# A change to a kernel

A Trainium2 kernel in Tile for eight cores. Each change is traced through the code before it is run; then its result is given, and at the end why.

## The inputs

From the reference program:

~~~python
kernel_name = 'mk_adj_ffn_d1_adj_r2_f66cbe'
~~~

The reference program's inputs, by name, type and shape, before any split over the cores:

~~~text
x: bfloat16 [4096, 128]
adj: bfloat16 [4096, 4096]
L0_gnn_x2: bfloat16 [4096, 128]
L0_gnn_eps1: bfloat16 [1]
L0_gnn_eps2: bfloat16 [1]
L0_gnn_W1: bfloat16 [3, 128, 128]
L0_gnn_b1: bfloat16 [3, 128]
L0_gnn_W2: bfloat16 [3, 128, 128]
L0_gnn_b2: bfloat16 [3, 128]
L0_gnn_Wm: bfloat16 [128, 256]
L0_gnn_bm: bfloat16 [128]
L0_ffn_sW1: bfloat16 [128, 128]
L0_ffn_sb1: bfloat16 [128]
L0_ffn_sW2: bfloat16 [128, 128]
L0_ffn_sb2: bfloat16 [128]
L0_ffn_sW3: bfloat16 [128, 128]
L0_ffn_sb3: bfloat16 [128]
L0_ffn_eW1: bfloat16 [4, 128, 128]
L0_ffn_eb1: bfloat16 [4, 128]
L0_ffn_eW2: bfloat16 [4, 128, 64]
L0_ffn_eb2: bfloat16 [4, 64]
L0_ffn_eW3: bfloat16 [4, 64, 128]
L0_ffn_eb3: bfloat16 [4, 128]
L0_ffn_gW: bfloat16 [128, 4]
L0_ffn_gb: bfloat16 [4]
~~~

## The kernel

This version passes the check below.

~~~python
import concourse.bass as bass
import concourse.tile as tile
from concourse import mybir
from concourse.libnrt import (
    PhysicalAddress,
    get_dma_mask_from_physical,
    logical_to_physical_core_id,
)
BF = mybir.dt.bfloat16
F32 = mybir.dt.float32
AF = mybir.ActivationFunctionType
ALU = mybir.AluOpType
X = mybir.AxisListType.X
N, D, ROWS = 4096, 128, 512
EPS = 1e-5
NCH = 4
CW = N // 4 // NCH
C = CW // 32
GROUPS = [(0, 384), (384, 128)]
LOADS = [("a", 0, [0]), ("a", 0, [1]), ("a", 0, [2]), ("w",), ("a", 0, [3]), ("a", 1, [0, 1]), ("a", 1, [2, 3])]
TAILS = [(0, [0, 1, 2]), (1, [0])]
MERGED = False
BANKS = 5
ORDER = None
def input_shard_spec():
    return {"adj": (("core_a", "core_b", "hbm"), None)}
class Plan:
    LAT = {
        "PE": {"PE": 0.0, "DVE": 0.18, "ACT": 0.19, "POOL": 0.2},
        "DVE": {"PE": 0.19, "DVE": 0.13, "ACT": 0.17, "POOL": 0.15},
        "ACT": {"PE": 0.2, "DVE": 0.15, "ACT": 0.14, "POOL": 0.15},
        "POOL": {"PE": 0.15, "DVE": 0.15, "ACT": 0.15, "POOL": 0.1},
    }
    def __init__(self, banks):
        self.ops, self.banks = [], banks
    def add(self, engs, deps, fn, ps=(), at=0.0):
        ps = (ps,) if isinstance(ps, str) else tuple(ps)
        self.ops.append((engs, sorted({d for d in deps if d is not None}), fn, ps, at))
        return len(self.ops) - 1
    def order(self, scale=None, beta=0.15):
        ops, n = self.ops, len(self.ops)
        used = {}
        users, prio = [[] for _ in range(n)], [0.0] * n
        left = {}
        for i, op in enumerate(ops):
            for d in op[1]:
                users[d].append(i)
            for p in op[3]:
                if p[:2] != "px":
                    left[p] = left.get(p, 0) + 1
        for i in reversed(range(n)):
            prio[i] = min(ops[i][0].values()) + max([prio[u] + 0.18 for u in users[i]], default=0.0)
        if scale:
            prio = [p * f for p, f in zip(prio, scale)]
        live, spare, last = set(), [0.0] * self.banks, {}
        end, where, start = [None] * n, [None] * n, [None] * n
        clock = {"PE": 0.0, "DVE": 0.0, "ACT": 0.0, "POOL": 0.0}
        wait = [len(op[1]) for op in ops]
        rdy = {}
        def release(i):
            rdy[i] = {e: max([ops[i][4]] + [end[d] + self.LAT[where[d]][e] for d in ops[i][1]]) for e in ops[i][0]}
        for i in range(n):
            if not wait[i]:
                release(i)
        seq = []
        while rdy:
            best = None
            for i, times in rdy.items():
                engs, _, _, ps, _ = ops[i]
                new = [p for p in ps if p[:2] != "px" and p not in live]
                low = 0.0
                if new:
                    if len(new) > len(spare):
                        continue
                    low = sorted(spare)[len(new) - 1]
                for e, c in engs.items():
                    t = max(clock[e], low, times[e])
                    for p in ps:
                        if p in used and used[p][1] != e:
                            t = max(t, used[p][0] + self.LAT[used[p][1]][e])
                    key = (t + 0.5 * c * (len(engs) > 1) - beta * prio[i], i)
                    if best is None or key < best[0]:
                        best = (key, i, e, t, t + c)
            if best is None:
                return None
            _, i, e, t, f = best
            start[i], end[i], where[i] = t, f, e
            clock[e] = f
            for p in ops[i][3]:
                used[p] = (f, e)
                if p[:2] == "px":
                    continue
                if p not in live:
                    spare.remove(min(spare))
                    live.add(p)
                left[p] -= 1
                last[p] = max(last.get(p, 0.0), f + 0.15)
                if not left[p]:
                    live.discard(p)
                    spare.append(last[p])
            del rdy[i]
            seq.append(i)
            for u in users[i]:
                wait[u] -= 1
                if not wait[u]:
                    release(u)
        return (seq, where, start, end) if len(seq) == n else None
    def table(self, r):
        seq, where, start, end = r
        rank = {i: k for k, i in enumerate(seq)}
        rows, free = [], None
        self.adj = max(start[i] for i in self.last)
        for i in sorted(seq, key=lambda i: (start[i], rank[i])):
            if where[i] == "PE":
                if free is not None:
                    cols = int((start[i] - free - 0.06) * 0.6 / 0.000515) // 32 * 32
                    if cols > 0:
                        rows.append((cols, "F"))
                if self.adj <= start[i]:
                    free = end[i]
            rows.append((i, where[i]))
        return rows
    def emit(self, table, fill):
        import json, zlib, base64
        L = []
        for i, e in table or self.table(self.order()):
            if e == "F":
                fill(i)
                continue
            k = int(self.nc.get_next_instruction_name()[2:])
            self.ops[i][2](e); yield i
            L.append((i, e, k, int(self.nc.get_next_instruction_name()[2:])))
        z = base64.b85encode(zlib.compress(json.dumps([L, [[{k: round(v, 3) for k, v in o[0].items()},o[1],o[3],round(o[4],2),o[2].__code__.co_firstlineno-6] for o in self.ops]]).encode(), 9)).decode()
        for q in range(0, len(z), 800):
            print('DAG', q // 800, z[q:q+800])
def kernel(tc: tile.TileContext, ins: dict, outs: list) -> None:
    nc = tc.nc
    x, adj, x2 = ins["x"], ins["adj"], ins["L0_gnn_x2"]
    G = lambda n: ins["L0_gnn_" + n]
    F = lambda n: ins["L0_ffn_" + n]
    row1 = lambda ap: ap[:].rearrange("(a b) -> a b", a=1)
    flat2 = lambda ap: ap.rearrange("p a b -> p (a b)")
    out = outs[0]
    ET = mybir.EngineType
    with (
        tc.sbuf_pool(name="const", bufs=1) as cp,
        tc.sbuf_pool(name="big", bufs=1) as bp,
        tc.psum_pool(name="px", bufs=1) as ppx,
        tc.psum_pool(name="warm", bufs=1) as pw,
        tc.psum_pool(name="ps", bufs=BANKS) as pp,
        tc.manual_schedule(engines={ET.PE, ET.Activation, ET.DVE, ET.Pool, ET.SP}),
    ):
        from concourse.masks import make_identity
        nc.scalar.preload_act_table_set("natural_log_exp_and_others")
        clock = [1.3]
        def load(dst, src, kb, slow=1.0):
            nc.sync.dma_start(out=dst, in_=src)
            clock[0] += kb * slow / 330 * 1.024
            return clock[0] + 1.0
        xt, x2t, xat, x2at, raws = {}, {}, {}, {}, {}
        def load_y(i, y, name, tiles, at):
            tiles[i] = bp.tile([128, C, D], BF, name=f"{name}_{i}")
            src = y[:, :].rearrange("(g s j c) d -> s g j (c d)", g=4, s=NCH, c=C)[i]
            at[i] = load(tiles[i][:].rearrange("p c d -> p (c d)"), src, 256)
        def load_adj(gi, cis):
            base, M = GROUPS[gi]
            MT, W = M // 128, len(cis) * CW
            raw = bp.tile([128, MT * 4, W], BF, name=f"raw{gi}_{cis[0]}")
            for g in range(4):
                c0 = g * (N // 4) + cis[0] * CW
                if MT == 1:
                    src = adj[base : base + M, c0 : c0 + W].rearrange("(q mm b) c -> mm b q c", q=2, b=2)
                    dst = raw[g * 32 : (g + 1) * 32].rearrange("p (b q) c -> p b q c", b=2)
                else:
                    src = adj[base : base + M, c0 : c0 + W].rearrange("(q mm mt) c -> mm mt q c", q=4, mt=MT)
                    dst = raw[g * 32 : (g + 1) * 32].rearrange("p (mt q) c -> p mt q c", mt=MT)
                at = load(dst, src, 32 * MT * 4 * W * 2 / 1024)
            for j, ci in enumerate(cis):
                raws[(gi, ci)] = (raw, j, at)
        rows = cp.tile([1, D + 8], BF, name="rows")
        wc = cp.tile([128, 2, 3, D], BF, name="wc")
        wm = cp.tile([128, 2, D], BF, name="wm")
        wat = 0.0
        for item in LOADS:
            if item[0] == "w":
                for v, n in enumerate(("W1", "W2")):
                    load(wc[:, v].rearrange("p j d -> p (j d)"), G(n)[:, :, :].rearrange("i o d -> (i o d)").rearrange("(p f) -> p f", p=128), 96)
                load(rows[:, 0:D], row1(G("bm")), 0)
                load(rows[:, D : D + 4], row1(F("gb")), 0)
                wat = load(wm[:], G("Wm")[:, :].rearrange("o (c d) -> o c d", c=2), 64)
                clock[0] += 0.45
                continue
            _, gi, cis = item
            fresh = [ci for ci in cis if ci not in xt]
            for ci in fresh:
                load_y(ci, x, "x", xt, xat)
            load_adj(gi, cis)
            for ci in fresh:
                load_y(ci, x2, "x2", x2t, x2at)
        ident = cp.tile([128, 128], BF, name="ident")
        make_identity(nc, ident[:])
        brow = cp.tile([14, 128], BF, name="brow")
        nc.gpsimd.dma_start(out=brow[0:3], in_=G("b1")[:, :])
        nc.gpsimd.dma_start(out=brow[3:6], in_=G("b2")[:, :])
        nc.gpsimd.dma_start(out=brow[6:10], in_=F("eb1")[:, :])
        nc.gpsimd.dma_start(out=brow[10:11], in_=row1(F("sb1")))
        nc.gpsimd.dma_start(out=brow[11:13], in_=F("eb2")[:, :].rearrange("(a b) c -> a (b c)", b=2))
        nc.gpsimd.dma_start(out=brow[13:14], in_=row1(F("sb2")))
        nc.gpsimd.dma_start(out=rows[:, D + 4 : D + 5], in_=row1(G("eps1")))
        nc.gpsimd.dma_start(out=rows[:, D + 5 : D + 6], in_=row1(G("eps2")))
        gw = cp.tile([128, 4], BF, name="gw")
        load(gw[:], F("gW")[:, :], 10)
        sw = cp.tile([128, 3, 128], BF, name="sw")
        load(sw[:, 0], F("sW1")[:, :], 32, 1.8)
        ew1 = cp.tile([128, 4, 128], BF, name="ew1")
        l1at = load(ew1[:], F("eW1")[:, :, :].rearrange("e f h -> f e h"), 128, 1.8)
        load(sw[:, 1], F("sW2")[:, :], 32, 1.8)
        ew2 = cp.tile([128, 4, 64], BF, name="ew2")
        l2at = load(ew2[:], F("eW2")[:, :, :].rearrange("e f h -> f e h"), 64, 1.8)
        load(sw[:, 2], F("sW3")[:, :], 32, 1.8)
        ew3 = cp.tile([128, 2, 128], BF, name="ew3")
        load(ew3[:], F("eW3")[:, :, :].rearrange("(a e) h o -> (e h) a o", a=2), 64, 1.8)
        b3 = cp.tile([5, 128], BF, name="b3")
        load(b3[0:4], F("eb3")[:, :], 2)
        l3at = load(b3[4:5], row1(F("sb3")), 1)
        xown = [cp.tile([128, M // 128, D], BF, name=f"xown{gi}") for gi, (_, M) in enumerate(GROUPS)]
        wz = cp.tile([128, 512], BF, name="wz")
        nc.vector.memset(wz[:], 0.0)
        ones = cp.tile([1, 128], BF, name="ones")
        nc.vector.memset(ones[:], 1.0)
        epst = cp.tile([128, 1], F32, name="epst")
        nc.vector.memset(epst[:], EPS)
        thr = cp.tile([128, 4, 4], F32, name="thr")
        nc.vector.memset(thr[:], 0.0)
        for i in range(1, 4):
            nc.vector.memset(thr[:, i, 0:i], -1e-37)
        every = []
        for gi, (base, M) in enumerate(GROUPS):
            ev = bp.tile([64, 8, 2 * D] if M == 128 else [128, 8, M], BF, name=f"every{gi}")
            nc.vector.memset(ev[:], 0.0)
            every.append(ev)
        warm = pw.tile([128, 512], F32, name="warm")
        for _ in range(14):
            nc.tensor.matmul(warm[:], lhsT=wz[:, 0:128], rhs=wz[:], start=True, stop=True)
        def fill(n):
            while n > 0:
                nc.tensor.matmul(warm[:, 0 : min(n, 512)], lhsT=wz[:, 0:128], rhs=wz[:, 0 : min(n, 512)], start=True, stop=True)
                n -= 512
        plan = Plan(BANKS); plan.nc = nc
        A = plan.add
        pe = lambda n, x=0.0: {"PE": 0.000515 * n + x}
        act = lambda n, aps=0: {"ACT": 0.052 + 0.093 * aps + 0.000833 * n}
        dve = lambda n, aps=0: {"DVE": 0.066 + 0.06 * aps + 0.001042 * n}
        both = lambda n, aps=0: {**act(n, aps), **dve(n, aps)}
        V = lambda deps, fn, c=0.085, **k: A({"DVE": c}, deps, fn, **k)
        banks = {}
        def bank(name, shape=None, dt=F32):
            if name not in banks:
                banks[name] = pp.tile(shape, dt, name="ps_" + name, tag="ps")
            return banks[name]
        def mmac(o, w, r, start=False, stop=True):
            nc.tensor.matmul(o, lhsT=w, rhs=r, start=start, stop=stop, skip_group_check=True)
        def evac(e, o, i, relu=False, b=None):
            if e == "ACT":
                if not relu:
                    nc.scalar.copy(out=o, in_=i)
                elif b is None:
                    nc.scalar.activation(out=o, in_=i, func=AF.Relu)
                else:
                    nc.scalar.activation(out=o, in_=i, func=AF.Relu, bias=b)
            else:
                if not relu:
                    nc.vector.tensor_copy(out=o, in_=i)
                elif b is None:
                    nc.vector.tensor_scalar(out=o, in0=i, scalar1=0.0, scalar2=None, op0=ALU.max)
                else:
                    nc.vector.tensor_scalar(out=o, in0=i, scalar1=b, scalar2=0.0, op0=ALU.add, op1=ALU.max)
        xn_, xns = {}, {}
        def norm(ci):
            st = bp.tile([128, C // 2, 6], F32, name=f"st{ci}")
            s4 = st[:].rearrange("p c (e t) -> p (c e) t", t=3)
            rs = bp.tile([128, C], F32, name=f"rs{ci}")
            nm = bp.tile([128, C], F32, name=f"nm{ci}")
            xn = xns[ci] = bp.tile([128, C, D], BF, name=f"xn{ci}")
            xt_ = xt[ci]
            s_ = [V([], lambda e, c=c: nc.vector.bn_stats(out=st[:, c // 2, :], in_=xt_[:, c : c + 2, :].rearrange("p c d -> p d c")), 0.335, at=xat[ci]) for c in range(0, C, 2)]
            d = A({"ACT": 0.19}, s_, lambda e: nc.scalar.activation(out=rs[:], in_=s4[:, :, 2], func=AF.Ln, bias=epst[:], scale=1.0 / D))
            r = A({"ACT": 0.1}, [d], lambda e: nc.scalar.activation(out=rs[:], in_=rs[:], func=AF.Exp, scale=-0.5))
            m = V([r], lambda e: nc.vector.scalar_tensor_tensor(out=nm[:], in0=s4[:, :, 1], scalar=-1.0, in1=rs[:], op0=ALU.mult, op1=ALU.mult))
            def go(e, c):
                if e == "ACT":
                    nc.scalar.activation(out=xn[:, c, :], in_=xt_[:, c, :], func=AF.Identity, scale=rs[:, c : c + 1], bias=nm[:, c : c + 1])
                else:
                    eng = nc.gpsimd if e == "POOL" else nc.vector
                    eng.tensor_scalar(out=xn[:, c, :], in0=xt_[:, c, :], scalar1=rs[:, c : c + 1], scalar2=nm[:, c : c + 1], op0=ALU.mult, op1=ALU.add)
            for c in range(C):
                xn_[(ci, c)] = A({"ACT": 0.387, "POOL": 0.421}, [m], lambda e, c=c: go(e, c))
        Ts, flip_, last_adj, accs = {}, {}, {}, {}
        def flip(gi, ci):
            M = GROUPS[gi][1]
            raw, j, at = raws[(gi, ci)]
            MT, nb = M // 128, C // 2
            r32 = raw[:].bitcast(F32)[:, :, j * 32 * nb : (j + 1) * 32 * nb]
            hb = nb if MT == 1 else nb // 2
            for h0 in range(0, nb, hb):
                T = bp.tile([128, hb, M], F32, name=f"T{gi}_{ci}_{h0}")
                done = []
                for mt in range(MT):
                    def go(e, mt=mt, h0=h0, T=T):
                        src = r32[:, mt * 4 : mt * 4 + 4].rearrange("p n (kk b) -> p n b kk", b=nb)[:, :, h0 : h0 + hb]
                        dst = T[:, :, mt * 128 : (mt + 1) * 128].rearrange("p b (n mm) -> p n b mm", n=4)
                        nc.vector.transpose(out=dst, in_=src)
                    done.append(V([], go, 0.335 if hb == 2 else 0.602, at=at))
                for b in range(hb):
                    Ts[(gi, ci, h0 + b)] = T[:, b, :].bitcast(BF).rearrange("p (m e) -> p m e", e=2)
                    flip_[(gi, ci, h0 + b)] = done
        def product(gi):
            M = GROUPS[gi][1]
            shared = M * 8 <= 2048
            names = (f"acc{gi}",) if shared else (f"acc{gi}_0", f"acc{gi}_1")
            accs[gi] = names, lambda v: bank(names[0], [128, 2, M])[:, v, :] if shared else bank(names[v], [128, M])[:]
            acc, prev = accs[gi][1], None
            for ci in range(NCH):
                for b in range(C // 2):
                    def go(e, ci=ci, b=b):
                        for c in (2 * b, 2 * b + 1):
                            rhs = Ts[(gi, ci, b)][:, :, c % 2]
                            first, last = ci == 0 and c == 0, ci == NCH - 1 and c == C - 1
                            mmac(acc(1), x2t[ci][:, c, :], rhs, first, last)
                            mmac(acc(0), xns[ci][:, c, :], rhs, first and not shared, last)
                    prev = A({"PE": 4 * M * 0.000515}, [prev, xn_[(ci, 2 * b)], xn_[(ci, 2 * b + 1)]] + flip_[(gi, ci, b)], go, ps=names, at=x2at[ci])
            last_adj[gi] = prev
        for ci in range(NCH):
            norm(ci)
            for gi in range(len(GROUPS)):
                flip(gi, ci)
        def own(e):
            pid = nc.gpsimd.partition_id()
            for gi, (base, M) in enumerate(GROUPS):
                src = x[bass.ds(pid * ROWS + base, M), :]
                if M == 128:
                    for b in range(2):
                        nc.gpsimd.dma_start(out=xown[gi][b * 64 : b * 64 + 64, 0], in_=src.rearrange("(p b) d -> b p d", b=2)[b])
                else:
                    nc.gpsimd.dma_start(out=xown[gi][:], in_=src.rearrange("(p mt) d -> p mt d", mt=M // 128))
        own_ = A({"POOL": 1.6}, [xn_[(0, c)] for c in range(C)], own)
        for gi in range(len(GROUPS)):
            product(gi)
        wT = cp.tile([128, 8, 128], BF, name="wT")
        bias = cp.tile([128, 14], F32, name="bias")
        escl = cp.tile([128, 2], F32, name="escl")
        sel = cp.tile([5, 4, 64], BF, name="sel")
        def tr_bias(e):
            nc.tensor.transpose(bank("pb", [128, 14], BF)[:], brow[:], ident[0:14, 0:14])
        d = A(pe(14, 0.1), [], tr_bias, ps="pb", at=7.0)
        bias_ = A({"ACT": 0.07}, [d], lambda e: nc.scalar.copy(out=bias[:], in_=bank("pb")[:]), ps="pb")
        d = A(pe(14, 0.1), [], lambda e: mmac(bank("pe", [128, 2])[:], ones[:], rows[:, D + 4 : D + 6], True), ps="pe", at=8.0)
        escl_ = V([d], lambda e: nc.vector.tensor_scalar(out=escl[:], in0=bank("pe")[:], scalar1=2.0, scalar2=None, op0=ALU.add), ps="pe")
        wt_ = {}
        for v in range(2):
            def tr(e, v=v):
                pt = bank(f"wt{v}", [128, 3, 128], BF)
                for j in range(3):
                    nc.tensor.transpose(pt[:, j], wc[:, v, j], ident[:])
            d = A({"PE": 0.25}, [], tr, ps=f"wt{v}", at=wat)
            d = A(act(384), [d], lambda e, v=v: nc.scalar.copy(out=wT[:, v * 3 : v * 3 + 3].rearrange("d i o -> d (i o)").rearrange("d (p j) -> d j p", j=3), in_=bank(f"wt{v}")[:]), ps=f"wt{v}")
            wt_[v] = A({"POOL": 0.574}, [d, escl_], lambda e, v=v: nc.gpsimd.tensor_scalar(out=wT[:, v * 3], in0=wT[:, v * 3], scalar1=escl[:, v : v + 1], scalar2=None, op0=ALU.mult))
        def trm(e):
            pt = bank("wt2", [128, 2, 128], BF)
            for j in range(2):
                nc.tensor.transpose(pt[:, j], wm[:, j], ident[:])
        d = A({"PE": 0.17}, [], trm, ps="wt2", at=wat)
        wt_[2] = A(act(256), [d], lambda e: nc.scalar.copy(out=wT[:, 6:8], in_=bank("wt2")[:]), ps="wt2")
        sel_ = A({"POOL": 0.336}, [], lambda e: nc.gpsimd.tensor_copy(out=sel[:], in_=ident[0:5, 0:4].unsqueeze(2).to_broadcast([5, 4, 64])), at=14.0)
        if MERGED:
            selb = cp.tile([14, 14, 128], BF, name="selb")
            selb_ = []
            for v in range(2):
                selb_.append(A({"POOL": 0.443}, [], lambda e, v=v: nc.gpsimd.tensor_copy(
                    out=selb[:, 0:6].rearrange("p (i v) m -> p i v m", v=2)[:, :, v],
                    in_=ident[0:14, 3 * v : 3 * v + 3].unsqueeze(2).to_broadcast([14, 3, 128]),
                ), at=14.0))
            selb_.append(A({"POOL": 0.976}, [], lambda e: nc.gpsimd.tensor_copy(out=selb[:, 6:14], in_=ident[0:14, 6:14].unsqueeze(2).to_broadcast([14, 8, 128])), at=14.0))
        pxs, fins = {}, {}
        for gi, (base, M) in enumerate(GROUPS):
            fins[gi] = bp.tile([128, M], BF, name=f"fin{gi}")
        def residuals(e):
            for gi, (base, M) in enumerate(GROUPS):
                pxs[gi] = ppx.tile([128, M // 128, D], F32, name=f"px{gi}")
                for t in range(M // 128):
                    mmac(pxs[gi][:, t, :], ones[:], rows[:, 0:D], t == 0, False)
                mmac(flat2(pxs[gi][:]), ident[:], flat2(xown[gi][:]), False, False)
        res_ = A(pe(1024, 0.1), [own_], residuals, ps=[f"px{gi}" for gi in range(len(GROUPS))], at=wat)
        def tail(gi, sub):
            MT, m0 = len(sub), sub[0]
            M = MT * 128
            tag = f"{gi}_{m0}"
            cols = slice(m0 * 128, m0 * 128 + M)
            mts = [slice(i * 128, (i + 1) * 128) for i in range(MT)]
            sb = lambda n, shape, dt=BF: bp.tile(shape, dt, name=f"{n}{tag}")
            one = MT == 1
            merged = one and MERGED
            K = lambda n: f"{n}_{tag}"
            B = lambda n, shape=None, dt=F32: bank(K(n), shape, dt)
            names, accf = accs[gi]
            shared = len(names) == 1
            h = sb("h", [128, 2, M])
            if shared and one:
                d = A(both(2 * M), [last_adj[gi]], lambda e, h=h: evac(e, h[:], bank(names[0])[:, :, cols]), ps=names[0])
                dep = [d, d]
            else:
                dep = [A(both(M), [last_adj[gi]], lambda e, v=v, h=h: evac(e, h[:, v], accf(v)[:, cols]), ps=names[0] if shared else names[v]) for v in range(2)]
            for i in range(3):
                hn = sb(f"h{i}_", [128, 2, M])
                if merged:
                    pre = A(pe(2 * M), [dep[0] if i == 0 else mm[0]] + selb_, lambda e, i=i: mmac(
                        flat2(B(f"c{i}", [128, 2, M])[:]), brow[:], flat2(selb[:, 2 * i : 2 * i + 2]), True, False), ps=K(f"c{i}"))
                    mm = [A(pe(M), [pre, dep[v], wt_[v]], lambda e, i=i, v=v, h=h: mmac(B(f"c{i}")[:, v], wT[:, v * 3 + i, :], h[:, v]), ps=K(f"c{i}")) for v in range(2)]
                    d = A(both(2 * M), mm, lambda e, i=i, hn=hn: evac(e, hn[:], B(f"c{i}")[:], True), ps=K(f"c{i}"))
                    dep = [d, d]
                else:
                    nd = []
                    for v in range(2):
                        k = f"c{i}{v}"
                        m = A(pe(M), [dep[v], wt_[v]], lambda e, i=i, v=v, h=h, k=k: mmac(B(k, [128, M])[:], wT[:, v * 3 + i, :], h[:, v], True), ps=K(k))
                        nd.append(A(both(M, 1), [m, bias_], lambda e, i=i, v=v, hn=hn, k=k: evac(e, hn[:, v], B(k)[:], True, bias[:, v * 3 + i : v * 3 + i + 1]), ps=K(k)))
                    dep = nd
                h = hn
            px = lambda mt: pxs[gi][:, m0 + mt, :]
            PX = f"px{gi}"
            mv, st = sb("mv", [128, MT, 2], F32), sb("sq", [128, MT, 6], F32)
            nm, rs = sb("nn", [128, MT], F32), sb("rt", [128, MT], F32)
            ag = []
            def merge(e, mt, h=h):
                for v in range(2):
                    mmac(px(mt), h[:, v, mts[mt]], wT[:, 6 + v, :], False, v == 1)
            for mt in range(MT):
                d = A(pe(256), dep + [res_, wt_[2]], lambda e, mt=mt: merge(e, mt), ps=PX)
                d = A(dve(128), [d], lambda e, mt=mt: nc.vector.bn_stats(out=st[:, mt, :], in_=px(mt)), ps=PX)
                ag.append(V([d], lambda e, mt=mt: nc.vector.bn_aggr(out=mv[:, mt, :], in_=st[:, mt, :]), 0.075))
            d = A({"ACT": 0.19}, ag, lambda e: nc.scalar.activation(out=rs[:], in_=mv[:, :, 1], func=AF.Ln, bias=epst[:]))
            n = r = A({"ACT": 0.1}, [d], lambda e: nc.scalar.activation(out=rs[:], in_=rs[:], func=AF.Exp, scale=-0.5))
            if MT > 1:
                n = V([r], lambda e: nc.vector.scalar_tensor_tensor(out=nm[:], in0=mv[:, :, 0], scalar=-1.0, in1=rs[:], op0=ALU.mult, op1=ALU.mult))
            xn1, xnT = sb("xm", [128, MT, D]), sb("xnT", [128, M])
            def center(e, mt):
                if e == "DVE":
                    nc.vector.tensor_scalar(out=xn1[:, mt, :], in0=px(mt), scalar1=mv[:, mt, 0:1], scalar2=rs[:, mt : mt + 1], op0=ALU.subtract, op1=ALU.mult)
                else:
                    nc.scalar.activation(out=xn1[:, mt, :], in_=px(mt), func=AF.Identity, scale=rs[:, mt : mt + 1], bias=nm[:, mt : mt + 1])
            tr = []
            for mt in range(MT):
                d = A({"DVE": 0.319, "ACT": 0.344} if mt % 2 else {"DVE": 0.319}, [n if mt % 2 else r], lambda e, mt=mt: center(e, mt), ps=PX)
                tr.append(A(pe(128, 0.03), [d], lambda e, mt=mt: nc.tensor.transpose(B("t", [128, M], BF)[:, mts[mt]], xn1[:, mt, :], ident[:]), ps=K("t")))
            xt_ = A(both(M), tr, lambda e: evac(e, xnT[:], B("t")[:]), ps=K("t"))
            S, S4 = [128, MT, 4], [128, MT, 4, 4]
            f32 = lambda n, shape=S: sb("g" + n, shape, F32)
            bc = lambda t: t[:].unsqueeze(2).to_broadcast(S)
            def logits(e):
                pl = B("l", S)
                for mt in range(MT):
                    mmac(pl[:, mt, :], ones[:], rows[:, D : D + 4], mt == 0, False)
                for mt in range(MT):
                    mmac(pl[:, mt, :], xnT[:, mts[mt]], gw[:])
            pl_ = A({"PE": 0.1 + 0.01 * MT}, [xt_], logits, ps=K("l"), at=l1at)
            nmx, lg, ex, sm, rc, gd = f32("mx", [128, MT]), f32("lg"), f32("ex"), f32("sm", [128, MT]), f32("rc", [128, MT]), f32("gd")
            eg, es, s2, r2, dif, rank = f32("eg"), f32("es"), f32("s2", [128, MT]), f32("r2", [128, MT]), f32("dif", S4), f32("rk")
            a = V([pl_], lambda e: nc.vector.tensor_reduce(out=nmx[:], in_=B("l")[:], axis=X, op=ALU.max, negate=True), ps=K("l"))
            b = V([a], lambda e: nc.vector.tensor_tensor(out=lg[:], in0=B("l")[:], in1=bc(nmx), op=ALU.add), ps=K("l"))
            if one:
                s_ = c = A({"ACT": 0.24}, [a], lambda e: nc.scalar.activation(out=ex[:, 0, :], in_=B("l")[:, 0, :], func=AF.Exp, bias=nmx[:], accum_out=sm[:]), ps=K("l"))
            else:
                c = A({"ACT": 0.103}, [b], lambda e: nc.scalar.activation(out=ex[:], in_=lg[:], func=AF.Exp))
                s_ = V([c], lambda e: nc.vector.tensor_reduce(out=sm[:], in_=ex[:], axis=X, op=ALU.add))
            k1 = V([b], lambda e: nc.vector.tensor_tensor(out=dif[:], in0=lg[:].unsqueeze(2).to_broadcast(S4), in1=lg[:].unsqueeze(3).to_broadcast(S4), op=ALU.subtract), 0.11)
            k2 = V([k1], lambda e: nc.vector.tensor_tensor(out=dif[:], in0=dif[:], in1=thr[:].unsqueeze(1).to_broadcast(S4), op=ALU.is_gt), 0.11)
            k3 = V([k2], lambda e: nc.vector.tensor_reduce(out=rank[:], in_=dif[:], axis=X, op=ALU.add), 0.11)
            d = V([s_], lambda e: nc.vector.reciprocal(out=rc[:], in_=sm[:]))
            d = V([d, c], lambda e: nc.vector.scalar_tensor_tensor(out=gd[:], in0=ex[:], scalar=-1.0, in1=bc(rc), op0=ALU.add, op1=ALU.mult))
            d = A({"ACT": 0.103}, [d], lambda e: nc.scalar.activation(out=eg[:], in_=gd[:], func=AF.Exp))
            if one:
                es_ = d = V([d, k3], lambda e: nc.vector.scalar_tensor_tensor(out=es[:, 0, :], in0=rank[:, 0, :], scalar=1.5, in1=eg[:, 0, :], op0=ALU.is_lt, op1=ALU.mult, accum_out=s2[:]))
            else:
                es_ = V([d, k3], lambda e: nc.vector.scalar_tensor_tensor(out=es[:], in0=rank[:], scalar=1.5, in1=eg[:], op0=ALU.is_lt, op1=ALU.mult))
                d = V([es_], lambda e: nc.vector.tensor_reduce(out=s2[:], in_=es[:], axis=X, op=ALU.add))
            r2_ = V([d], lambda e: nc.vector.reciprocal(out=r2[:], in_=s2[:]))
            h1, h2 = sb("hx", [128, 5, M]), sb("hy", [128, 3, M])
            if merged:
                p1 = A(pe(512), [tr[0]] + selb_, lambda e: mmac(flat2(B("p1", [128, 4, 128])[:]), brow[:], flat2(selb[:, 6:10]), True, False), ps=K("p1"))
                p2 = A(pe(512), [p1], lambda e: mmac(flat2(B("p2", [128, 4, 128])[:]), brow[:], flat2(selb[:, 10:14]), True, False), ps=K("p2"))
                m1 = [A(pe(128), [p1, xt_], lambda e, x=x: mmac(B("p1")[:, x], ew1[:, x, :], xnT[:]), ps=K("p1"), at=l1at) for x in range(4)]
                m1.append(A(pe(128), [p2, xt_], lambda e: mmac(B("p2")[:, 0], sw[:, 0, :], xnT[:]), ps=K("p2"), at=l1at))
                e1 = [A(both(256), m1[2 * q : 2 * q + 2], lambda e, q=q: evac(e, h1[:, 2 * q : 2 * q + 2], B("p1")[:, 2 * q : 2 * q + 2], True), ps=K("p1")) for q in range(2)]
                e1.append(A(both(128), m1[4:], lambda e: evac(e, h1[:, 4], B("p2")[:, 0], True), ps=K("p2")))
                m2 = [A(pe(256), [e1[a], p2], lambda e, a=a: [mmac(B("p2")[q * 64 : (q + 1) * 64, 1 + a], ew2[:, 2 * a + q, :], h1[:, 2 * a + q]) for q in range(2)], ps=K("p2"), at=l2at) for a in range(2)]
                m2.append(A(pe(128), [e1[2], p2], lambda e: mmac(B("p2")[:, 3], sw[:, 1, :], h1[:, 4]), ps=K("p2"), at=l2at))
                d = A(both(384), m2, lambda e: evac(e, h2[:], B("p2")[:, 1:4], True), ps=K("p2"))
                e2 = [d, d, d]
            else:
                e1, e2 = [], []
                for x_ in (4, 0, 1, 2, 3):
                    k = f"x{x_}"
                    m = A(pe(M), [xt_], lambda e, x=x_, k=k: mmac(B(k, [128, M])[:], sw[:, 0, :] if x == 4 else ew1[:, x, :], xnT[:], True), ps=K(k), at=l1at)
                    bb = bias[:, 10:11] if x_ == 4 else bias[:, 6 + x_ : 7 + x_]
                    e1.append(A(both(M, 1), [m], lambda e, x=x_, k=k, bb=bb: evac(e, h1[:, x], B(k)[:], True, bb), ps=K(k)))
                e1 = e1[1:] + e1[:1]
                for a in range(3):
                    k = f"y{a}"
                    if a < 2:
                        m = A(pe(2 * M), e1[2 * a : 2 * a + 2], lambda e, a=a, k=k: [mmac(B(k, [128, M])[q * 64 : (q + 1) * 64, :], ew2[:, 2 * a + q, :], h1[:, 2 * a + q], True) for q in range(2)], ps=K(k), at=l2at)
                        bb = bias[:, 11 + a : 12 + a]
                    else:
                        m = A(pe(M), [e1[4]], lambda e, k=k: mmac(B(k, [128, M])[:], sw[:, 1, :], h1[:, 4], True), ps=K(k), at=l2at)
                        bb = bias[:, 13:14]
                    e2.append(A(both(M, 1), [m], lambda e, a=a, k=k, bb=bb: evac(e, h2[:, a], B(k)[:], True, bb), ps=K(k)))
            gT, hg = sb("gT", [5, M]), sb("hg", [128, 2, M])
            gw5, gwb = sb("gw5", [128, MT, 5]), sb("gwb", [128, 5, 64])
            nc.gpsimd.memset(gwb[:, 4, 0:1] if one else gw5[:, :, 4:5], 1.0)
            if one:
                d = A({"DVE": 0.265}, [es_, r2_], lambda e: nc.vector.tensor_scalar(out=gwb[:, 0:4], in0=es[:, 0, :].unsqueeze(2).to_broadcast([128, 4, 64]), scalar1=r2[:], scalar2=None, op0=ALU.mult))
                def gmm(e):
                    pb = B("b", [128, 3, 128])
                    for a in range(2):
                        mmac(pb[:, a], flat2(gwb[:, 2 * a : 2 * a + 2]), ident[:], True)
                    mmac(pb[0:5, 2], gwb[:, :, 0], ident[:], True)
                m = A(pe(384, 0.1), [d], gmm, ps=K("b"))
                d = A(dve(256), [m] + e2[:2], lambda e: nc.vector.tensor_tensor(out=hg[:], in0=h2[:, 0:2], in1=B("b")[:, 0:2], op=ALU.mult), ps=K("b"))
                gt_ = A(both(128), [m], lambda e: evac(e, gT[:], B("b")[0:5, 2]), ps=K("b"))
                hg_ = [d, d]
            else:
                d = V([es_, r2_], lambda e: nc.vector.tensor_tensor(out=gw5[:, :, 0:4], in0=es[:], in1=bc(r2), op=ALU.mult))
                def tmm(e):
                    pw = B("w", [5, M])
                    for mt in range(MT):
                        mmac(pw[:, mts[mt]], gw5[:, mt, :], ident[:], True)
                m = A(pe(M, 0.1), [d], tmm, ps=K("w"))
                gt_ = A(both(M), [m], lambda e: evac(e, gT[:], B("w")[:]), ps=K("w"))
                hg_ = []
                for a in range(2):
                    k = f"b{a}"
                    m = A(pe(M), [gt_, sel_], lambda e, a=a, k=k: mmac(B(k, [128, M])[:], flat2(sel[:, 2 * a : 2 * a + 2]), gT[:], True), ps=K(k))
                    hg_.append(A(dve(M), [m, e2[a]], lambda e, a=a, k=k: nc.vector.tensor_tensor(out=hg[:, a], in0=h2[:, a], in1=B(k)[:], op=ALU.mult), ps=K(k)))
            l3 = [A(pe(M), [e2[2], xt_], lambda e: [mmac(px(mt), h2[:, 2, mts[mt]], sw[:, 2, :], False, False) for mt in range(MT)], ps=PX, at=l3at)]
            l3.append(A(pe(M), [gt_, l3[0]], lambda e: [mmac(px(mt), gT[:, mts[mt]], b3[:], False, False) for mt in range(MT)], ps=PX))
            l3.append(A(pe(M, 0.03), [hg_[0], l3[1]], lambda e: [mmac(px(mt), hg[:, 0, mts[mt]], ew3[:, 0, :], False, False) for mt in range(MT)], ps=PX))
            l3.append(A(pe(M, 0.03), [hg_[1], l3[2]], lambda e: [mmac(px(mt), hg[:, 1, mts[mt]], ew3[:, 1, :], False, True) for mt in range(MT)], ps=PX))
            A(both(M), [l3[3]], lambda e: evac(e, fins[gi][:, cols], flat2(pxs[gi][:, m0 : m0 + MT, :])), ps=PX)
        plan.last = list(last_adj.values())
        ends = {}
        for gi, sub in TAILS:
            tail(gi, sub)
            ends[len(plan.ops) - 1] = gi
        with tc.collective(replica_groups=[list(range(8))], shared_outs=[e[:] for e in every], sems=len(GROUPS)) as cc:
            done = [ends[i] for i in plan.emit(ORDER, fill) if i in ends]
            done = [gi for k, gi in enumerate(done) if gi not in done[k + 1 :]]
            for arm in tc.SwitchCoreId([mybir.EngineType.Pool], n=128):
                rank_ = arm.logical % 8
                first = arm.logical - rank_
                dst = logical_to_physical_core_id(first, arm.node_id_4)
                pa = PhysicalAddress.from_phys(dst, node_id=arm.node_id_4)
                total = 0
                for r in range(8):
                    s = logical_to_physical_core_id(first + r, arm.node_id_4)
                    total += bin(get_dma_mask_from_physical(s, dst)).count("1")
                for gi in done:
                    halves = 2 if GROUPS[gi][1] == 128 else 1
                    for b in range(halves):
                        to = every[gi][:, rank_, b * D : b * D + D] if halves == 2 else every[gi][:, rank_, :]
                        fro = fins[gi][b * 64 : b * 64 + 64] if halves == 2 else fins[gi][:]
                        cc.remote_dma(
                            to, fro, remote_sem=cc.sems[gi], pid=pa.pnc, routing_id=pa.rid,
                            dma_engine_mask=get_dma_mask_from_physical(arm.pa.phys, dst),
                        )
                    if rank_ == 0:
                        cc.wait_inc(cc.sems[gi], total * halves, acquire=[every[gi][:]])
            for gi in done:
                base, M = GROUPS[gi]
                per = max(M // 128, 2)
                dsto = out[:, :].rearrange("(r m) d -> r m d", r=8)[:, base : base + M, :].rearrange("r (p mt) d -> p r (mt d)", mt=per)
                nc.sync.dma_start(out=dsto, in_=every[gi][:])
~~~

## The check

Each version is built for the chip and then run in the instruction-level simulator with its race detector on. The run must end, and the outputs must be finite and agree with the reference within bounds. A version can fail by a data race, a semaphore race, a deadlock, NaN or inf, wrong values, a read of memory that it has not written, or a refusal by the build. The simulator fills memory that was never written with NaN and refuses most reads of bytes that still belong to an earlier tile. Tile gives a tile its slot at its first write; tiles of one tag take their slots in the order in which the code first writes them, while other ready work may be reordered; a deadlock over slots is found when the kernel is built.

## Change 1, to the kernel above

~~~diff
--- before.py
+++ after.py
@@ -230,6 +230,8 @@
         nc.vector.memset(ones[:], 1.0)
         epst = cp.tile([128, 1], F32, name="epst")
         nc.vector.memset(epst[:], EPS)
+        half = cp.tile([128, 4], F32, name="half")
+        nc.vector.memset(half[:], -0.5)
         thr = cp.tile([128, 4, 4], F32, name="thr")
         nc.vector.memset(thr[:], 0.0)
         for i in range(1, 4):
@@ -349,7 +351,6 @@
         wT = cp.tile([128, 8, 128], BF, name="wT")
         bias = cp.tile([128, 14], F32, name="bias")
         escl = cp.tile([128, 2], F32, name="escl")
-        sel = cp.tile([5, 4, 64], BF, name="sel")
         def tr_bias(e):
             nc.tensor.transpose(bank("pb", [128, 14], BF)[:], brow[:], ident[0:14, 0:14])
         d = A(pe(14, 0.1), [], tr_bias, ps="pb", at=7.0)
@@ -371,7 +372,6 @@
                 nc.tensor.transpose(pt[:, j], wm[:, j], ident[:])
         d = A({"PE": 0.17}, [], trm, ps="wt2", at=wat)
         wt_[2] = A(act(256), [d], lambda e: nc.scalar.copy(out=wT[:, 6:8], in_=bank("wt2")[:]), ps="wt2")
-        sel_ = A({"POOL": 0.336}, [], lambda e: nc.gpsimd.tensor_copy(out=sel[:], in_=ident[0:5, 0:4].unsqueeze(2).to_broadcast([5, 4, 64])), at=14.0)
         if MERGED:
             selb = cp.tile([14, 14, 128], BF, name="selb")
             selb_ = []
@@ -438,8 +438,8 @@
                 d = A(pe(256), dep + [res_, wt_[2]], lambda e, mt=mt: merge(e, mt), ps=PX)
                 d = A(dve(128), [d], lambda e, mt=mt: nc.vector.bn_stats(out=st[:, mt, :], in_=px(mt)), ps=PX)
                 ag.append(V([d], lambda e, mt=mt: nc.vector.bn_aggr(out=mv[:, mt, :], in_=st[:, mt, :]), 0.075))
-            d = A({"ACT": 0.19}, ag, lambda e: nc.scalar.activation(out=rs[:], in_=mv[:, :, 1], func=AF.Ln, bias=epst[:]))
-            n = r = A({"ACT": 0.1}, [d], lambda e: nc.scalar.activation(out=rs[:], in_=rs[:], func=AF.Exp, scale=-0.5))
+            d = A({"POOL": 0.1}, ag, lambda e: nc.gpsimd.tensor_scalar(out=rs[:], in0=mv[:, :, 1], scalar1=EPS, scalar2=None, op0=ALU.add))
+            n = r = A({"POOL": 0.1}, [d], lambda e: nc.gpsimd.tensor_tensor(out=rs[:], in0=rs[:], in1=half[:, 0:MT], op=ALU.pow))
             if MT > 1:
                 n = V([r], lambda e: nc.vector.scalar_tensor_tensor(out=nm[:], in0=mv[:, :, 0], scalar=-1.0, in1=rs[:], op0=ALU.mult, op1=ALU.mult))
             xn1, xnT = sb("xm", [128, MT, D]), sb("xnT", [128, M])
@@ -464,7 +464,7 @@
                     mmac(pl[:, mt, :], xnT[:, mts[mt]], gw[:])
             pl_ = A({"PE": 0.1 + 0.01 * MT}, [xt_], logits, ps=K("l"), at=l1at)
             nmx, lg, ex, sm, rc, gd = f32("mx", [128, MT]), f32("lg"), f32("ex"), f32("sm", [128, MT]), f32("rc", [128, MT]), f32("gd")
-            eg, es, s2, r2, dif, rank = f32("eg"), f32("es"), f32("s2", [128, MT]), f32("r2", [128, MT]), f32("dif", S4), f32("rk")
+            eg, es, s2, dif, rank = f32("eg"), f32("es"), f32("s2", [128, MT]), f32("dif", S4), f32("rk")
             a = V([pl_], lambda e: nc.vector.tensor_reduce(out=nmx[:], in_=B("l")[:], axis=X, op=ALU.max, negate=True), ps=K("l"))
             b = V([a], lambda e: nc.vector.tensor_tensor(out=lg[:], in0=B("l")[:], in1=bc(nmx), op=ALU.add), ps=K("l"))
             if one:
@@ -483,7 +483,9 @@
             else:
                 es_ = V([d, k3], lambda e: nc.vector.scalar_tensor_tensor(out=es[:], in0=rank[:], scalar=1.5, in1=eg[:], op0=ALU.is_lt, op1=ALU.mult))
                 d = V([es_], lambda e: nc.vector.tensor_reduce(out=s2[:], in_=es[:], axis=X, op=ALU.add))
-            r2_ = V([d], lambda e: nc.vector.reciprocal(out=r2[:], in_=s2[:]))
+            gw5 = sb("gw5", [128, MT, 5])
+            nc.gpsimd.memset(gw5[:, :, 4:5], 1.0)
+            gw_ = A({"POOL": 0.15}, [es_, d], lambda e: nc.gpsimd.tensor_tensor(out=gw5[:, :, 0:4], in0=es[:], in1=bc(s2), op=ALU.divide))
             h1, h2 = sb("hx", [128, 5, M]), sb("hy", [128, 3, M])
             if merged:
                 p1 = A(pe(512), [tr[0]] + selb_, lambda e: mmac(flat2(B("p1", [128, 4, 128])[:]), brow[:], flat2(selb[:, 6:10]), True, False), ps=K("p1"))
@@ -514,31 +516,24 @@
                         bb = bias[:, 13:14]
                     e2.append(A(both(M, 1), [m], lambda e, a=a, k=k, bb=bb: evac(e, h2[:, a], B(k)[:], True, bb), ps=K(k)))
             gT, hg = sb("gT", [5, M]), sb("hg", [128, 2, M])
-            gw5, gwb = sb("gw5", [128, MT, 5]), sb("gwb", [128, 5, 64])
-            nc.gpsimd.memset(gwb[:, 4, 0:1] if one else gw5[:, :, 4:5], 1.0)
+            def tmm(e):
+                for mt in range(MT):
+                    mmac(B("w", [5, M])[:, mts[mt]], gw5[:, mt, :], ident[:], True)
+            m = A(pe(M), [gw_], tmm, ps=K("w"))
+            gt_ = A(both(M), [m], lambda e: evac(e, gT[:], B("w")[:]), ps=K("w"))
+            def gmm(e, k, a, o):
+                for mt in range(MT):
+                    for q in range(2):
+                        mmac(o[q * 64 : q * 64 + 64, mts[mt]], gw5[:, mt, 2 * a + q : 2 * a + q + 1].to_broadcast([128, 64]), ident[:], True)
             if one:
-                d = A({"DVE": 0.265}, [es_, r2_], lambda e: nc.vector.tensor_scalar(out=gwb[:, 0:4], in0=es[:, 0, :].unsqueeze(2).to_broadcast([128, 4, 64]), scalar1=r2[:], scalar2=None, op0=ALU.mult))
-                def gmm(e):
-                    pb = B("b", [128, 3, 128])
-                    for a in range(2):
-                        mmac(pb[:, a], flat2(gwb[:, 2 * a : 2 * a + 2]), ident[:], True)
-                    mmac(pb[0:5, 2], gwb[:, :, 0], ident[:], True)
-                m = A(pe(384, 0.1), [d], gmm, ps=K("b"))
-                d = A(dve(256), [m] + e2[:2], lambda e: nc.vector.tensor_tensor(out=hg[:], in0=h2[:, 0:2], in1=B("b")[:, 0:2], op=ALU.mult), ps=K("b"))
-                gt_ = A(both(128), [m], lambda e: evac(e, gT[:], B("b")[0:5, 2]), ps=K("b"))
+                m = A(pe(512), [gw_], lambda e: [gmm(e, "b", a, B("b", [128, 2, 128])[:, a]) for a in range(2)], ps=K("b"))
+                d = A(dve(256), [m] + e2[:2], lambda e: nc.vector.tensor_tensor(out=hg[:], in0=h2[:, 0:2], in1=B("b")[:], op=ALU.mult), ps=K("b"))
                 hg_ = [d, d]
             else:
-                d = V([es_, r2_], lambda e: nc.vector.tensor_tensor(out=gw5[:, :, 0:4], in0=es[:], in1=bc(r2), op=ALU.mult))
-                def tmm(e):
-                    pw = B("w", [5, M])
-                    for mt in range(MT):
-                        mmac(pw[:, mts[mt]], gw5[:, mt, :], ident[:], True)
-                m = A(pe(M, 0.1), [d], tmm, ps=K("w"))
-                gt_ = A(both(M), [m], lambda e: evac(e, gT[:], B("w")[:]), ps=K("w"))
                 hg_ = []
                 for a in range(2):
                     k = f"b{a}"
-                    m = A(pe(M), [gt_, sel_], lambda e, a=a, k=k: mmac(B(k, [128, M])[:], flat2(sel[:, 2 * a : 2 * a + 2]), gT[:], True), ps=K(k))
+                    m = A(pe(2 * M), [gw_], lambda e, a=a, k=k: gmm(e, k, a, B(k, [128, M])[:]), ps=K(k))
                     hg_.append(A(dve(M), [m, e2[a]], lambda e, a=a, k=k: nc.vector.tensor_tensor(out=hg[:, a], in0=h2[:, a], in1=B(k)[:], op=ALU.mult), ps=K(k)))
             l3 = [A(pe(M), [e2[2], xt_], lambda e: [mmac(px(mt), h2[:, 2, mts[mt]], sw[:, 2, :], False, False) for mt in range(MT)], ps=PX, at=l3at)]
             l3.append(A(pe(M), [gt_, l3[0]], lambda e: [mmac(px(mt), gT[:, mts[mt]], b3[:], False, False) for mt in range(MT)], ps=PX))
~~~

### Trace

1. The hunks in order.
   - Constants: a new SBUF tile `half` [128, 4] F32, filled with -0.5 on DVE.
   - `sel` [5, 4, 64] goes, and with it the Pool copy `sel_`.
   - In `tail`, the Ln and Exp pair on ACT becomes two Pool ops on `rs`: add `EPS`, then `pow` with `half[:, 0:MT]`.
   - `r2` goes from the F32 list.
   - The reciprocal `r2_` goes. `gw5` [128, MT, 5] and its memset of column 4 move up, and a Pool `divide` writes columns 0:4.
   - `gwb` and the old gate blocks go. Both tails now use `tmm` into bank `w`, then `gmm` into `b` (tail 1) or `b0` and `b1` (tail 0). `gmm` uses a broadcast column of `gw5` as stationary operand.

2. `half`: does its writer precede its reader, and is it wide enough? `nc.vector.memset(half[:], -0.5)` is traced before the plan is emitted and covers all 4 columns. `TAILS` gives MT = 3 and MT = 1, so the slices are 0:3 and 0:1. The pow's operands are all [128, MT]: `rs` F32, `rs`, `half[:, 0:MT]`. The DVE to Pool dependency is on a tile that Tile tracks, so it gets a semaphore. Closed.

3. Pool operands in the norm. The add reads `mv[:, :, 1]`, SBUF F32 with a step of 2 elements, and writes `rs`, SBUF. No operand is in PSUM; the Trainium skill's PSUM page says GpSimd cannot touch that memory, so `px(mt)` must not appear here, and it does not: `bn_stats` on DVE still reads it. `scalar1=EPS` is an immediate. The plan dependency is `ag`, all MT aggregations, so every column of `mv` is written. For tail 0 that is three `bn_aggr` ops, for tail 1 one.

4. Are the add and the pow, back to back on Pool through `rs`, ordered? The GPSIMD page warns that consecutive Pool instructions are no barrier between cores. Here both use partitions 0 to 127 with the same mapping, so core k reads only what core k wrote; and `rs` is a tile with a recorded read after write. The pow is in place, element on element, with the same access pattern. Closed on the second ground.

5. Value of the pow: (var + 1e-5)^(-0.5), which is what Exp(-0.5·Ln(var + eps)) gave. The base is at least 1e-5, so no NaN comes from a negative or zero base. Whether the builder accepts `ALU.pow` in a Pool tensor-tensor is not settled by the Trainium skill; no printed line refuses it. It stays as a residual risk. The consumers `center` and `nm` depend on `r` or on `n`, which is built from `r`.

6. Gate weights. In tail 1, `es_ = d` is the op with `accum_out=s2[:]`; in tail 0, `d` is the reduce into `s2`. `gw_` depends on `[es_, d]`, so both `es` and `s2` are complete. Shapes are out [128, MT, 4], in0 [128, MT, 4], and `bc(s2)` [128, MT, 4]. s2 sums two values of exp(p - 1), here `exp((ex-1)*-...)` as in the unchanged lines: `gd = (ex - 1)·rc`, a finite number, so its exponentials are positive. Two ranks lie below 1.5, so s2 is above zero and the divide is finite. Result es/s2 equals es·r2 up to rounding, stored bf16 as before. Do any readers of `r2` or `sel` remain? The two readers of `r2` and the one of `sel` are all in removed lines; the `MERGED` block uses `selb`. Closed.

7. Who writes all five columns of `gw5`? The memset writes column 4, traced on Pool before the plan; the divide writes 0:4. `tmm` reads `gw5[:, mt, :]`, all five, and `gmm` reads one column among 0 to 3. With a=0, q=0: column 0; a=1, q=1: column 3. No unwritten byte is read.

8. `gmm` numerically. lhsT is [128, 64] with every column gw5[:, mt, j], rhs is `ident`, so out[m, n] = gw5[n, mt, j] for the 64 partitions m. For a=0, partitions 0:64 carry expert 0 and 64:128 expert 1, matching `h2[:, a]`, which was built by `ew2[:, 2 * a + q, :]` into `q * 64`. The column slice `mts[mt]` gives tokens mt·128 on, the layout of `h2`. For tail 0, a=1, mt=2, q=1: partitions 64:128, columns 256:384, gw5 column 3. Right.

9. Does one `start=True` damage another matmul in the bank? Tail 0 puts 6 of them in one [128, 384] F32 bank, 1536 bytes; tail 1 puts 4 in [128, 256], 1024 bytes. The PSUM page states that the flag clears bits over the bank and the written quadrants, not data. No matmul here accumulates on another, so every column keeps its one product. All have K = 128, so no two row tiles meet in a bank. `tmm` likewise writes 128-column pieces, 5 partitions each.

10. Stationary operand with step 0: the TensorE page's fast-load range for the column step, -1,023 to 1,024, contains 0, and start partition 64 is a legal column tile for 64 columns. Bf16 on both sides.

11. Banks and deadlock. Tag `ps` has 5 slots. `b0` and `b1` no longer wait for `gt_`, so they may open earlier and be held until `e2[a]`. Could the y tiles then find no slot? During tail 0 the longest holders are `acc1`, `b0` and `b1`: 3 of 5. If tail 1 is in its gates, `acc1` is already evacuated, so the holders are `b0`, `b1` and `b`: again 3. If tail 1 leads, `acc0_0`, `acc0_1` and `b`: 3. Banks `w`, `l`, `t`, `x`, `y` and `c` need no further slot to be drained. So `order` always has a way on, and Tile's first writes follow that emission.

12. Counts per bank name. Tail 1: `w` is used by its matmul and its evacuation; `b` by its matmul and the multiply. Both ops name their bank in `ps`, so `left` reaches zero. `gT` is now evacuated from `B("w")[:]`, [5, M] to [5, M], for both tails; `l3[1]` waits on `gt_`. The multiply's `B("b")[:]` is [128, 2, 128] and its dependencies include `e2[:2]`. Only one of its inputs is PSUM.

13. Closures: `gw5` is created before `tmm` and `gmm` within each `tail` call, so each call has its own tile. `o` is built inside the lambda from `bank`, with the shape supplied at the first call. SBUF falls by `gwb` and `sel`, and grows by `half`.

14. Forecast: no race, slot cycle or value fault follows from the lines. The riskiest new access is the broadcast-column matmul into a shared bank; it closes by one `start=True` write per region without accumulation. What remains is whether the builder takes `pow` and `divide` on Pool. The version is expected to pass.

Verdict before the run: it passes the check (chance of passing: 77 in 100).

### Result

The version was refused by the build.

~~~text
AssertionError: tensor_tensor on nc.gpsimd: divide with in0 dt.float32, in1 dt.float32 and out dt.bfloat16 has no Pool-engine datapath: with a floating-point out the Pool engine runs only pow, or add, subtract and mult on floating-point inputs (neuron-cc: NCC_IBIR766 "the Pool engine only supports pow/add/subtract/mult for float TensorTensor", or NCC_IXCG966 / NCC_IXCG083 when in0 is a 32- or 64-bit integer); use nc.vector.tensor_tensor
~~~

## Trying a fix

The message refuses a `tensor_tensor` on `nc.gpsimd` whose op is divide, with in0 and in1 float32 and out bfloat16. Only the new `gw_` line matches: `es` and `s2` are F32 tiles and `gw5` is BF. With a floating-point output a Pool `tensor_tensor` runs only pow, or add, subtract and mult on floating-point inputs, so the operation is the fault, not a shape, an order or a value; it is raised when the plan emits that op. Step 14 left Pool's divide open as a residual risk without finding it refused. The repair has to form `es / s2` on an engine that has the operation. The message names `nc.vector.tensor_tensor`; moving this one op there keeps the reciprocal and `r2` removed, and `tmm` and `gmm` unchanged. The only other new Pool `tensor_tensor` is the pow on F32 `rs` and `half`, which the message lists as supported; it stays.

~~~diff
--- before.py
+++ after.py
@@ -486,5 +486,5 @@
             gw5 = sb("gw5", [128, MT, 5])
             nc.gpsimd.memset(gw5[:, :, 4:5], 1.0)
-            gw_ = A({"POOL": 0.15}, [es_, d], lambda e: nc.gpsimd.tensor_tensor(out=gw5[:, :, 0:4], in0=es[:], in1=bc(s2), op=ALU.divide))
+            gw_ = V([es_, d], lambda e: nc.vector.tensor_tensor(out=gw5[:, :, 0:4], in0=es[:], in1=bc(s2), op=ALU.divide))
             h1, h2 = sb("hx", [128, 5, M]), sb("hy", [128, 3, M])
             if merged:
~~~

The refused pair of engine and operation no longer occurs, and the plan books the op on DVE, where it is issued. Both inputs start at partition 0 in SBUF, and `s2` is positive. DVE writes columns 0:4 while the Pool memset keeps column 4, as tail 0 did before the change. What the refusal may still hide is the step-0 stationary operand in `gmm`, or the accuracy of pow. At most three gate banks wait on later banks, leaving two of five. Chance of passing: 80 in 100.

The patched version stopped with an error in the simulator.

~~~text
concourse.bass_interp.WorkerFailure: Worker process crashed during simulation: 1 (exit code 1), 2 (exit code 1), 3 (exit code 1), 4 (exit code 1), 5 (exit code 1), 6 (exit code 1), 7 (exit code 1), 8 (exit code 1)
Worker 1 raised NotImplementedError: DVE TensorTensor wait:S[DVE_88]>=91 out=[dt.bfloat16@gw50_0_283_set:[[15, 128], [5, 3], [1, 4]]] in=[dt.float32@ges0_0_279_set:[[12, 128], [1, 12]], dt.float32@gs20_0_280_set:[[3, 128], [1, 3], [0, 4]]] op=AluOpType.divide  update:S[DVE_88]++1 layer=timed_kernel: divide has no VectorE implementation on trn2 (neuron-cc rejects it); use GpSimd
(The other workers' errors are in this exception's `raised`, and on stderr.)
~~~

### A second try, on top of the first

The first fault is gone: the kernel builds. The first patch fell short, because it moved the divide to an engine that does not run it either. The new message names a DVE TensorTensor with out `gw50_0`, inputs `ges0_0` and `gs20_0` and op divide, and says divide has no VectorE implementation on trn2. The tag `0_0` and the count of 3 mark tail 0; tail 1 issues the same op. Its closing advice to use GpSimd meets the first refusal, which bars divide on Pool for a bfloat16 output. So the quotient has to be formed without divide. `nc.vector.reciprocal` already runs on F32 tiles for `rc`, and the first message lists mult for Pool on floating-point inputs. A reciprocal in place on `s2`, then a Pool mult by `bc(s2)`, supplies it and keeps the gate product on Pool, without `r2`.

~~~diff
--- before.py
+++ after.py
@@ -486,5 +486,6 @@
             gw5 = sb("gw5", [128, MT, 5])
             nc.gpsimd.memset(gw5[:, :, 4:5], 1.0)
-            gw_ = V([es_, d], lambda e: nc.vector.tensor_tensor(out=gw5[:, :, 0:4], in0=es[:], in1=bc(s2), op=ALU.divide))
+            d = V([d], lambda e: nc.vector.reciprocal(out=s2[:], in_=s2[:]))
+            gw_ = A({"POOL": 0.15}, [es_, d], lambda e: nc.gpsimd.tensor_tensor(out=gw5[:, :, 0:4], in0=es[:], in1=bc(s2), op=ALU.mult))
             h1, h2 = sb("hx", [128, 5, M]), sb("hy", [128, 3, M])
             if merged:
~~~

No divide is left in the kernel. The plan edge from the `s2` sum to the reciprocal and from there to the mult emits them in that order, and Tile orders the engines over the tracked tiles. `s2` has no other reader and is positive, so the in-place reciprocal is safe. The run had reached tail 0's gates, past its pow. Still untried are the step-0 stationary operand of `gmm`, the final values and the new emission order. Chance of passing: 85 in 100.

The patched version passed the check.

The run confirms that reciprocal and Pool multiply build and give values within bounds; the patched version was not run on a chip. The patch cures the fault for the check, since no `divide` is left. It gives up one part of the change: the reciprocal is back on DVE, in place on `s2`. The pow, the removal of `sel` and `r2`, and the new `gmm` stay. The code shows no other place to mend.

## Why change 1 failed

The deciding rules come from the two messages. With a floating-point output a Pool `tensor_tensor` runs only pow, or add, subtract and mult on floating-point inputs; VectorE has no `divide` on trn2. A `tensor_tensor` divide with a bf16 output therefore runs on neither engine. Before the change the lines were safe because `nc.vector.reciprocal` wrote `r2` and a DVE multiply applied it, so no `divide` was issued.

On a chip. The build refuses this version, so no program exists and nothing reaches a chip.

The trace in hindsight. Step 6 went wrong. It checked the shapes, dependencies and value of the divide ("the divide is finite") and closed without asking whether Pool takes `ALU.divide`. Step 5 put that question for `pow` alone and left it open; step 14 joined "`pow` and `divide` on Pool" as a residual and still forecast a pass. The printed lines gave engine, operation and dtypes, but not the rule, which came with the message. The original kernel gave a hint: it formed the same quotient by `nc.vector.reciprocal` and a multiply, and no Pool `tensor_tensor` stands in it at all.

Other slips: step 11 counts only some holders of the five slots and asserts that `order` always has a way on without running it; the patched version keeps those banks and builds. Step 10 leans on the column-step range for fast weight load, which the TensorE page gives for a full 128-column weight, while these stationary operands have 64 columns; the patched version ran with them in the simulator. Step 13 has `gwb` and `sel` alone shrinking SBUF, though `r2` went too. Step 6's "exp(p - 1)" is wrong: `gd = (ex - 1)·rc` is p - rc, not p - 1; the exponentials are positive either way.

To carry over. When a change moves an elementwise operation to another engine or gives it another ALU operation, check the ALU operation together with the input and output dtypes against what that engine supports. Here, by the messages, a float-output Pool `tensor_tensor` may use `pow`, or add, subtract or mult on floating-point inputs, but not `divide`, and VectorE has no `divide` on trn2 either; a reciprocal and a multiply form the quotient.
